# A change to a kernel

A Trainium2 kernel in raw Bass. Each change is traced through the code before it is run; then its result is given, and at the end why.

## The inputs

From the reference program:

~~~python
kernel_name = 'mk_flamingo_gated_d2_seqx_r8_606c4e'
~~~

The reference program's inputs, by name, type and shape:

~~~text
x: float32 [128, 64, 128]
ctx_1024: float32 [128, 64, 128]
mask_1x1xSxS2_ff0: float32 [1, 1, 64, 64]
mask_BxS2_bk1: bool [128, 64]
g_xattn: float32 [2]
g_ffn: float32 [2]
L0_xattn_Wq: float32 [128, 128]
L0_xattn_bq: float32 [128]
L0_xattn_Wk: float32 [128, 128]
L0_xattn_bk: float32 [128]
L0_xattn_Wv: float32 [128, 128]
L0_xattn_bv: float32 [128]
L0_xattn_Wo: float32 [128, 128]
L0_xattn_bo: float32 [128]
L0_ffn_router_w: float32 [8, 128]
L0_ffn_w_fc: float32 [8, 128, 512]
L0_ffn_b_fc: float32 [8, 512]
L0_ffn_w_proj: float32 [8, 512, 128]
L0_ffn_b_proj: float32 [8, 128]
L1_xattn_Wq: float32 [128, 128]
L1_xattn_bq: float32 [128]
L1_xattn_Wk: float32 [128, 128]
L1_xattn_bk: float32 [128]
L1_xattn_Wv: float32 [128, 128]
L1_xattn_bv: float32 [128]
L1_ffn_W1: float32 [512, 128]
L1_ffn_b1: float32 [512]
L1_ffn_W2: float32 [128, 512]
L1_ffn_b2: float32 [128]
~~~

## The kernel

This version passes the check below. Parts that the changes do not touch are left out, as marked.

~~~python
from contextlib import ExitStack
import concourse.bass as bass
from concourse import mybir
ALU = mybir.AluOpType
ACT = mybir.ActivationFunctionType
AX_X = mybir.AxisListType.X
F32 = mybir.dt.float32
F32R = mybir.dt.float32r
BF16 = mybir.dt.bfloat16
U8 = mybir.dt.uint8
U32 = mybir.dt.uint32
P = 128
BATCH, SEQ, DM = 128, 64, 128
NTOK = BATCH * SEQ
TILES = NTOK // P
QUAD = 4
SUPERS = TILES // QUAD
ST = QUAD * P
HEADS, DH = 16, 8
GROUPS = HEADS // 2
# ... lines 21 to 26 left out
EXPERTS = 8
REGION = NTOK + RT
ETILES = (2 * NTOK + EXPERTS * (RT - 1)) // RT
RW = DM + 4
SPARE = ETILES - 2 * NTOK // RT
PADDED = EXPERTS + SPARE
MAGIC = 12582912.0
HID = 512
CHUNKS = HID // P
CT = 2 * QUAD
NCH = TILES // CT
RING = 4
# ... lines 39 to 45 stand in the diff
    tokens_to, weights_to, ball, tables, ends = (g[n] for n in ("tokens_to", "weights_to", "ball", "tables", "ends"))
    wq, wk, wv, wo, bv, bo = (sb(f"a_{n}", [P, DM], F32) for n in ("wq", "wk", "wv", "wo", "bv", "bo"))
    bq, bk = (sb(f"a_{n}", [P, 1], F32) for n in ("bq", "bk"))
    mask = sb("a_mask", [P, SEQ], F32)
    ctx_in = sb("a_ctx_in", [P, CTX_RING, QUAD, DM], F32)
    diff1, var1, nmr = (sb(f"a_{n}", [P, TILES], F32) for n in ("diff1", "var1", "nmr"))
    xn = sb("a_xn", [P, 2, QUAD, DM], F32)
    xn_t = sb("a_xn_t", [P, ST], F32)
    ctx_t = sb("a_ctx_t", [P, ST], F32)
# ... lines 55 to 59 left out
    probs = sb("a_probs", [P, 4, HEADS, SEQ], F32)
    top = sb("a_top", [P, 4, HEADS], F32)
    probs_t = sb("a_probs_t", [P, 2, GROUPS, P], F32)
    rsum = sb("a_rsum", [P, HEADS], F32)
    heads = sb("a_heads", [P, HEADS, DH], F32)
    heads_t = sb("a_heads_t", [P, P], F32)
    gated = sb("a_gated", [P, QUAD, DM], F32)
    TE = [P, CT, EXPERTS]
    rw = sb("r_rw", [EXPERTS, DM], F32)
    rw_t = sb("r_rw_t", [P, EXPERTS], F32)
    bias_rows = sb("r_bias_rows", [EXPERTS * (CHUNKS + 1), P], F32)
# ... lines 71 to 73 left out
    mv = sb("r_mv", [P, TILES, 2], F32)
# ... lines 75 to 77 left out
    logits, work, order, earlier = (sb(f"r_{n}", TE, F32) for n in ("logits", "work", "order", "earlier"))
    hot = sb("r_hot", [P, 2, CT, EXPERTS], F32)
# ... lines 80 to 83 left out
    before, ones = (sb(f"r_{n}", [P, P], BF16) for n in ("before", "ones"))
    total, upto, resets = (sb(f"r_{n}", [P, EXPERTS, CT + 1], F32) for n in ("total", "upto", "resets"))
    base, count, ntile, tile_end, skip = (sb(f"r_{n}", [P, EXPERTS], F32)
# ... lines 87 to 90 left out
    wk1, wv1, bv1 = (sb(f"n_{n}", [P, DM], F32) for n in ("wk1", "wv1", "bv1"))
# ... lines 92 to 94 left out
    ps_s = ctx.enter_context(nc.psum_tensor("a_ps_s", [P, BANDS, 2, QUAD, SEQ], F32))
    ps_pt = [ctx.enter_context(nc.psum_tensor(f"a_ps_pt{j}", [P, 4, P], F32)) for j in range(2)]
    ps_1 = ctx.enter_context(nc.psum_tensor("a_ps_1", [P, QUAD, P], F32))
    ps_o = ctx.enter_context(nc.psum_tensor("a_ps_o", [P, 512], F32))
    x_in = [sem(f"x_in{n}") for n in range(len(X_LOADS))]
    raw_in = [sem(f"r_raw_in{u}") for u in range(2)]
    sent = [sem(f"r_sent{r}") for r in range(RING)]
    loaded = [sem(f"a_loaded{b}") for b in range(CTX_RING)]
    keys_out, values_out = ([sem(f"n_{n}_out{u}") for u in range(2)] for n in ("keys", "values"))
# ... lines 104 to 114 stand in the diff
     ids, ends_ready, table_step, tables_ready, padded) = (sem("r_" + n) for n in (
         "rw_in", "bias_in", "consts", "const_step", "resets_set", "mv_ready", "var2_ready", "rstd2_ready", "nmr2_ready", "row_ready",
         "x2t_ps", "x2t_sb", "l_ps", "l_sb", "small_ps", "small_sb", "hi_done", "lo_done", "weights_out", "first_pick",
         "second_pick", "ratio_ready", "cn_ps", "placed", "gate_set", "ids", "ends_ready", "table_step", "tables_ready",
         "padded"))
    (kv_in, k1_ps, k1_sb, v1_ps, v1_raw, v1_sb) = (sem("n_" + n) for n in (
        "kv_in", "k1_ps", "k1_sb", "v1_ps", "v1_raw", "v1_sb"))
    FIRST_OPS, SECOND_OPS, PLACE_OPS, GATE_OPS = 5, 8, 7, 4
    CONSTS = 10
# ... lines 124 to 132 stand in the diff
        return bank[:].rearrange("p a b -> p (a b)")
    def exps_of(t):
        return 2 * min(t + 1, TILES)
    def rows_sent(c):
        return 16 * 2 * CT * (c // RING + 1)
    def padding(eng, n, first):
        for columns, src in ((slice(0, DM), zeros[:].unsqueeze(1).broadcast_to([P, RT // P, DM])),
# ... lines 140 to 147 left out
    def _(sp):
        def load_x(n):
            first, end = X_LOADS[n]
            sp.dma_start(x_sb[:, first:end, :], x_view[:, first:end, :]).then_inc(x_in[n], 16)
        def load_ctx(n):
            if n >= CTX_RING:
                sp.wait_ge(ct_ps, n - CTX_RING + 1)
# ... lines 155 to 159 left out
        def store_values(v):
            sp.wait_ge(v1_sb, v + 1)
            sp.dma_start(g["values"][:, QUAD * v:QUAD * v + QUAD, :], values1[:, v % 2]).then_inc(values_out[v % 2], 16)
# ... lines 163 to 170 left out
        for n, name in enumerate(("g_xattn", "g_ffn")):
            sp.dma_start(tg[:, 2 * n:2 * n + 2], d[name].partition_broadcast(P)).then_inc(gates_in, 16)
        for dst, name in ((wv, "Wv"), (wo, "Wo")):
# ... lines 174 to 187 left out
        sp.dma_start(bias_rows[EXPERTS * CHUNKS:, :], d["L0_ffn_b_proj"]).then_inc(bias_in, 16)
# ... lines 189 to 226 left out
        sp.wait_ge(weights_out, 16 * EXPERTS)
# ... lines 228 to 231 left out
    def _(pool):
        pool.memset(ident[:], 0.0).then_inc(ident_step, 1)
# ... lines 234 to 239 left out
        for u in range(2):
            for r in range(2):
                column = vals[u][SEQ * r:SEQ * r + SEQ].rearrange("p t b (g w) -> p (t b g) w", w=2 * VW)
# ... lines 243 to 247 left out
        pool.tensor_scalar(bo[:], bo[:], tg[:, 0:1], None, ALU.mult).then_inc(bo_set, 1)
        pool.wait_ge(bo_set, 1)
        def routing_consts(nth):
# ... lines 251 to 263 left out
            if nth == 2:
                pool.iota(order[:], pattern=[[0, CT], [-1, EXPERTS]], base=EXPERTS, channel_multiplier=0,
# ... lines 266 to 268 left out
                pool.iota(base[:], pattern=[[REGION, EXPERTS]], base=0, channel_multiplier=0,
                          allow_small_or_imprecise_dtypes=True).then_inc(consts, 1)
                pool.iota(total[:, :, 0], pattern=[[REGION, EXPERTS]], base=0, channel_multiplier=0,
# ... lines 272 to 275 left out
                    pool.iota(every[:, :, k, DM], pattern=[[2 * P, RING * CT]], base=k, channel_multiplier=2,
                              allow_small_or_imprecise_dtypes=True).then_inc(ids, 1)
                    pool.memset(every[:, :, k, DM + 2:RW], 0.0).then_inc(ids, 1)
        for s in STEPS:
# ... lines 280 to 285 stand in the diff
                    if m == 0:
                        pool.wait_ge(consts, 2)
                    pool.tensor_tensor(rstd2[:, four], mv[:, four, 1], power[:, 0], ALU.add).then_inc(var2_ready, 1)
                    pool.wait_ge(var2_ready, m + 1)
                    pool.tensor_tensor(rstd2[:, four], rstd2[:, four], power[:, 1], ALU.pow).then_inc(rstd2_ready, 1)
                if there(t - 4, TILES) and j % 2:
                    pool.wait_ge(y_sb, t - 3)
                    if j == 1:
# ... lines 294 to 303 stand in the diff
                if j == 0 and s % 2 == 0 and RING <= c < NCH:
                    pool.wait_ge(sent[c % RING], rows_sent(c - RING))
                    pool.tensor_scalar(rows[:, c % RING, :, :, DM], rows[:, c % RING, :, :, DM],
                                       2.0 * P * CT * RING, 1.0, ALU.add, ALU.mult).then_inc(ids, 1)
# ... lines 308 to 321 left out
    @block.scalar
    def _(act):
        def spread_keys(n, heads_of):
# ... lines 325 to 335 stand in the diff
        def copy_context(n):
            act.wait_ge(ct_ps, n + 1)
            act.activation(ctx_t[:], flat(ps_1), ACT.Copy).then_inc(ct_sb, 1)
        def copy_x(n):
            act.wait_ge(xt_ps, n + 1)
            act.activation(xn_t[:], flat(ps_pt[0]), ACT.Copy).then_inc(xt_sb, 1)
        def queries(n):
            if n >= 2:
                act.wait_ge(s_ps, n * 2 - 2)
            act.wait_ge(q_ps, n + 1)
            act.activation(q_t[:, n % 2], flat(ps_pt[0]), ACT.Identity, bias=bq[:, 0:1], scale=DH ** -0.5)\
                .then_inc(q_sb, 1)
        def std(tiles, nth):
            act.wait_ge(var_ready, nth + 1)
# ... lines 350 to 356 stand in the diff
        act.wait_ge(k_ps, 1)
        spread_keys(0, (0, 1))
        copy_x(0)
# ... lines 360 to 376 stand in the diff
            act.activation(keys1[:, v % 2], band(1), ACT.Identity, bias=bk1[:, 0:1]).then_inc(k1_sb, 1)
# ... lines 378 to 387 stand in the diff
            for h in range(2):
                act.wait_ge(pt_ps, t * 2 - 3 + h)
# ... lines 390 to 396 stand in the diff
            if m // 2 >= RING:
                act.wait_ge(sent[r], rows_sent(m // 2 - RING))
            for k in ks:
                t2 = QUAD * m + k
                act.activation(rows[:, r, QUAD * (m % 2) + k, :, 0:DM],
                               x_sb[:, t2].unsqueeze(1).broadcast_to([P, 2, DM]), ACT.Identity,
                               bias=nmr2[:, t2:t2 + 1], scale=rstd2[:, t2:t2 + 1]).then_inc(row_ready, 1)
        def copy_small():
            act.wait_ge(small_ps, 2)
            act.activation(rw_t[:], ps_pt[0][:, 0, 0:EXPERTS], ACT.Copy).then_inc(small_sb, 1)
            act.activation(ball[:, :, 0:CHUNKS], ps_pt[0][:, 1, 0:EXPERTS * CHUNKS]
                           .rearrange("p (e a) -> p e a", e=EXPERTS), ACT.Copy).then_inc(small_sb, 1)
            act.activation(ball[:, :, CHUNKS], ps_pt[0][:, 1, EXPERTS * CHUNKS:EXPERTS * (CHUNKS + 1)], ACT.Copy)\
                .then_inc(small_sb, 1)
        def copy_x2(m):
# ... lines 412 to 414 left out
            act.activation(x2_t[:], ps_pt[0][:], ACT.Copy).then_inc(x2t_sb, 1)
        def high_parts(e):
# ... lines 417 to 420 left out
            act.activation(hi, raw[:, e % 2], ACT.Copy).then_inc(hi_done, 1)
# ... lines 422 to 424 left out
                act.wait_ge(gate_set, GATE_OPS * c)
            act.activation(ratio[:], diff[:], ACT.Exp).then_inc(ratio_ready, 1)
        for s in STEPS:
# ... lines 428 to 470 stand in the diff
        for e in range(1, EXPERTS, 2):
            padding_of(act, e)
    @block.tensor
    def _(pe):
        def scores(j, u):
            for t in range(2):
                for i in range(BANDS):
                    for b in range(2):
                        at = slice(P * (j + t) + SEQ * b, P * (j + t) + SEQ * b + SEQ)
                        quarter = slice(32 * i, 32 * i + 32)
                        mm = pe.matmul(ps_s[SEQ * b:SEQ * b + SEQ, i, t], q_t[quarter, u, at], spread[quarter, u, :, at],
                                       start=True, stop=True)
            return mm
        def transpose_context(n):
# ... lines 485 to 487 left out
            for k in range(QUAD):
                mm = pe.transpose(ps_1[:, k], ctx_in[:, n % CTX_RING, k, :], ident[:])
            mm.then_inc(ct_ps, 1)
        def transpose_x(n):
            pe.wait_ge(xn_ready, QUAD * n + QUAD)
            for k in range(QUAD):
                mm = pe.transpose(ps_pt[0][:, k], xn[:, n % 2, k, :], ident[:])
            mm.then_inc(xt_ps, 1)
        def keys(n):
            pe.wait_ge(ct_sb, n + 1)
            pe.matmul(flat(ps_1), wk[:], ctx_t[:], start=True, stop=True).then_inc(k_ps, 1)
        def queries(n):
            pe.wait_ge(xt_sb, n + 1)
            pe.matmul(flat(ps_pt[0]), wq[:], xn_t[:], start=True, stop=True).then_inc(q_ps, 1)
        def values(n):
            pe.wait_ge(k_sb, n * 4 + 4)
# ... lines 504 to 524 stand in the diff
        pe.wait_ge(k_in, 32)
        keys(0)
        transpose_x(0)
        pe.wait_ge(q_in, 32)
        queries(0)
        pe.wait_ge(w_in, 16 * 6)
        values(0)
        def small_transposes(t):
            pe.wait_ge(rw_in, 16)
            pe.wait_ge(bias_in, 32)
            rows_of_bias = EXPERTS * (CHUNKS + 1)
            pe.transpose(ps_pt[0][:, 0, 0:EXPERTS], rw[:], ident[0:EXPERTS, 0:EXPERTS]).then_inc(small_ps, 1)
            pe.transpose(ps_pt[0][:, 1, 0:rows_of_bias], bias_rows[:],
                         ident[0:rows_of_bias, 0:rows_of_bias]).then_inc(small_ps, 1)
        def transpose_x2(m):
# ... lines 540 to 542 left out
            for k in range(QUAD):
                mm = pe.transpose(ps_pt[0][:, k], rows[:, m // 2 % RING, QUAD * (m % 2) + k, 0, 0:DM], ident[:])
            mm.then_inc(x2t_ps, 1)
        def router(m):
# ... lines 547 to 549 left out
            for k in range(QUAD):
                at = LOGITS_AT + 32 * (m % 2) + EXPERTS * k
                mm = pe.matmul(ps_o[:, at:at + EXPERTS], x2_t[:, k], rw_t[:], start=True, stop=True)
            mm.then_inc(l_ps, 1)
        def counts(c):
            pe.wait_ge(second_pick, SECOND_OPS * c + SECOND_OPS)
            for at, sums in ((0, before), (1, ones)):
                mm = pe.matmul(ps_o[:, COUNTS_AT + 64 * at:COUNTS_AT + 64 * at + 64], sums[:],
                               chosen[:].rearrange("p t e -> p (t e)"), start=True, stop=True)
            mm.then_inc(cn_ps, 1)
        for s in STEPS:
            n, u, m = s + 1, s % 2, s - 2
            for j in range(QUAD):
                t = s * QUAD + j
                if there(t, TILES) and j % 2 == 0:
                    if j == 0:
                        pe.wait_ge(q_sb, s + 1)
                        pe.wait_ge(k_sb, s * 4 + 4)
# ... lines 568 to 578 stand in the diff
                        pe.wait_ge(placed, PLACE_OPS * min((s - 7) // 2, NCH - 1) + 2)
                    if s % 2 and there(c, NCH):
                        pe.wait_ge(l_sb, min(s - 3, SUPERS))
                        counts(c)
                    if there(s - 3, SUPERS):
                        router(s - 3)
                if there(t - 3, TILES):
                    pe.wait_ge(v_sb, (t - 3) // QUAD * 4 + 4)
                    pe.wait_ge(pt_sb, t * 2 - 4)
                    for gr in range(GROUPS):
                        for b in range(2):
                            cols = slice(2 * VW * gr, 2 * VW * gr + 2 * VW)
# ... lines 591 to 612 stand in the diff
                                              .rearrange("p j k -> p (j k)"), ident[:])
# ... lines 614 to 619 stand in the diff
                        pe.wait_ge(q_sb, 1)
# ... lines 621 to 648 stand in the diff
        def row_stats(n):
            first, end = X_LOADS[n]
            dve.wait_ge(x_in[n], 16)
            for t in range(first, end):
                dve.bn_stats(stats[:, t], x_sb[:, t]).then_inc(stats1, 1)
        def variances(tiles, nth):
            mu, df, var = mean[:, tiles], diff1[:, tiles], var1[:, tiles]
            two = stats[:, tiles]
            dve.wait_ge(stats1, tiles.stop)
            dve.tensor_tensor(mu, two[:, :, 1], two[:, :, 4], ALU.add).then_inc(step1, 1)
            dve.tensor_tensor(df, two[:, :, 1], two[:, :, 4], ALU.subtract).then_inc(step1, 1)
# ... lines 660 to 675 left out
        def wide(x):
            return x.unsqueeze(2).broadcast_to(TE)
# ... lines 678 to 691 left out
        def second_choice(c):
# ... lines 693 to 702 left out
            dve.tensor_tensor(diff[:], best[:, 1], best[:, 0], ALU.subtract).then_inc(second_pick, 1)
# ... lines 704 to 734 left out
        def gates(c):
# ... lines 736 to 746 left out
            dve.tensor_scalar(rows[:, r, :, 0, DM + 1], inv[:], tg[:, 2:3], None, ALU.mult).then_inc(gate_set, 1)
# ... lines 748 to 761 left out
        def values(s):
            if s == 0:
                dve.wait_ge(ones_set, 4)
                dve.wait_ge(w_in, 16 * 6)
            dve.wait_ge(v_ps, s + 1)
            if s >= 2:
                dve.wait_ge(o_ps, (s - 1) * QUAD)
            for b in range(2):
                for r in range(2):
                    src = ps_1[SEQ * b:SEQ * b + SEQ].rearrange("p t (g r e) -> p t g r e", r=2, e=DH)
                    bias = bv[SEQ * b:SEQ * b + SEQ].rearrange("p (g r e) -> p g r e", r=2, e=DH)
                    out = vals[s % 2][SEQ * r:SEQ * r + SEQ, :, b].rearrange("p t (g w) -> p t g w", w=2 * VW)
                    dve.tensor_tensor(out[:, :, :, VW * r:VW * r + DH], src[:, :, :, r],
                                      bias[:, :, r].unsqueeze(1).broadcast_to([SEQ, QUAD, GROUPS, DH]),
                                      ALU.add).then_inc(v_sb, 1)
        def take_logits(m):
# ... lines 778 to 780 left out
            dve.tensor_copy(logits[:, QUAD * (m % 2):QUAD * (m % 2) + QUAD].rearrange("p t e -> p (t e)"),
                            ps_o[:, LOGITS_AT + 32 * (m % 2):LOGITS_AT + 32 * (m % 2) + 32]).then_inc(l_sb, 1)
        def row_offsets(m):
            four = slice(QUAD * m, QUAD * m + QUAD)
            dve.wait_ge(rstd2_ready, m + 1)
            dve.scalar_tensor_tensor(out=nmr2[:, four], in0=mv[:, four, 0], scalar=-1.0, in1=rstd2[:, four],
                                     op0=ALU.mult, op1=ALU.mult).then_inc(nmr2_ready, 1)
        def add_bias(n):
# ... lines 789 to 791 left out
            xs = x_sb[:, QUAD * n:QUAD * n + QUAD, :]
            dve.tensor_tensor(xs, xs, bo[:].unsqueeze(1).broadcast_to([P, QUAD, DM]), ALU.add).then_inc(bo_added, 1)
        def low_parts(e):
            dve.wait_ge(hi_done, e + 1)
            own_parts = parts[:, e % 2].rearrange("p (k w) n -> p k w n", w=2)
            dve.tensor_tensor(own_parts[:, :, 1], raw[:, e % 2], own_parts[:, :, 0].bitcast(F32), ALU.subtract)\
                .then_inc(lo_done, 1)
        for s in STEPS:
            for j in range(QUAD):
# ... lines 801 to 815 stand in the diff
                        dve.wait_ge(pt_ps, t * 2 - 6)
                    dve.tensor_tensor(probs[:, j].rearrange("p (i k) q -> p i k q", i=BANDS), ps_s[:, :, j % 2],
                                      mask[:].unsqueeze(1).unsqueeze(1).broadcast_to([P, BANDS, QUAD, SEQ]),
                                      ALU.subtract).then_inc(s_sb, 1)
                if there(t - 3, TILES):
                    dve.wait_ge(o_ps, t - 2)
                    if t - 3 >= 1:
                        dve.wait_ge(ot_ps, t - 3)
                    o = ps_o[:, 0:VB].rearrange("p (h w) -> p h w", w=VW)
                    dve.reciprocal(rsum[:], o[:, :, DH]).then_inc(rsum_ready, 1)
                c = (s - 5) // 2
                if j == 1 and there(s - 3, SUPERS):
                    take_logits(s - 3)
                if j == 1 and s % 2 and there(c, NCH):
                    take_counts(c)
                if there(t - 3, TILES):
# ... lines 832 to 839 stand in the diff
                    if j == 2:
                        gates(c)
                c = (s - 4) // 2
                if s % 2 == 0 and there(c, NCH):
                    if j == 1:
# ... lines 845 to 850 stand in the diff
                    add_bias(s + 1)
                if j == 3 and s % 2 and there(s // 2, EXPERTS):
                    low_parts(s // 2)
                if there(t, TILES):
                    dve.wait_ge(s_sb, t + 1)
                    dve.tensor_reduce(top[:, j], probs[:, j], AX_X, ALU.max).then_inc(top_ready, 1)
# ... lines 857 to 865 left out
                if v is not None:
                    if v == 0:
                        dve.wait_ge(kv_in, 64)
                    dve.wait_ge(v1_ps, v + 1)
                    if v >= 2:
                        dve.wait_ge(values_out[v % 2], 16 * (v // 2))
                    dve.tensor_tensor(values1[:, v % 2],
                                      band(2 + v % 2).rearrange("p (k c) -> p k c", c=DM),
                                      bv1[:].unsqueeze(1).broadcast_to([P, QUAD, DM]), ALU.add).then_inc(v1_raw, 1)
# ... lines 875 to 882 left out
        then(dve.tensor_tensor(count[:], total[:, :, 0], base[:], ALU.subtract))
        then(dve.tensor_scalar(ntile[:], count[:], 1.0 / RT, (RT - 1.0) / RT - 0.5 + 0.5 / RT, ALU.mult, ALU.add))
        then(dve.tensor_scalar(ntile[:], ntile[:], MAGIC, MAGIC, ALU.add, ALU.subtract))
# ... lines 886 to 890 left out
        for e in range(EXPERTS):
# ... lines 892 to 906 left out
def there(n, count):
    return not isinstance(n, int) or 0 <= n < count
# ... lines 909 to 915 left out
def layer1_attention(nc, ctx, d, g, sb, sem):
    x_sb, ident, tg = g["x_sb"], g["ident"], g["tanh_gates"]
# ... lines 918 to 931 left out
    mv = sb("c_mv", [P, TILES, 2], F32)
    std = sb("c_std", [P, TILES], F32)
    xn = sb("c_xn", [P, 2, QUAD, DM], F32)
    xn_t = sb("c_xn_t", [P, ST], F32)
    q = sb("c_q", [P, ST], F32)
    ntop = sb("c_ntop", [P, 2, QUAD], F32)
    probs = sb("c_probs", [P, 2, QUAD, P], F32)
# ... lines 939 to 941 left out
    def bank(name):
        return ctx.enter_context(nc.psum_tensor(name, [P, QUAD, P], F32))
    ps_x, ps_q, ps_pt, ps_w = (bank(f"c_ps_{n}") for n in ("x", "q", "pt", "w"))
    ps_s, ps_o = ([bank(f"c_ps_{n}{u}") for u in range(2)] for n in "so")
    two_in = [sem(f"c_two_in{n}") for n in range(len(TWO_LOADS))]
    k_in, m_in, v_in = ([sem(f"c_{n}_in{u}") for u in range(2)] for n in "kmv")
# ... lines 948 to 952 left out
    (w_in, q_in, mask_cast, consts, terms, wpeak_ready, wrows_ps, wboth_ready, wpeaks_ps,
# ... lines 954 to 956 left out
     pt_ps, pt_sb, o_ps, gain_ready, x_out, stats_out, warmed) = (sem("c_" + n) for n in names)
# ... lines 958 to 966 left out
    def _(sp):
# ... lines 968 to 976 left out
        def load_values(n):
            sp.dma_start(vals[:, n % 2], g["values"][:, n * QUAD:n * QUAD + QUAD, :]).then_inc(v_in[n % 2], 16)
# ... lines 979 to 997 left out
        for n in range(2, SUPERS + 1):
# ... lines 999 to 1002 left out
            if n > 2:
                sp.wait_ge(o_ps, n - 2)
                load_values(n - 1)
    @block.gpsimd
    def _(pool):
# ... lines 1008 to 1018 left out
        pool.memset(term_q[32:33, 0:SEQ], 1.0).then_inc(terms, 1)
        pool.memset(term_q[64:65, SEQ:P], 1.0).then_inc(terms, 1)
        def add_results(n):
# ... lines 1022 to 1024 left out
            pool.tensor_tensor(x_sb[:, tiles(n)], x_sb[:, tiles(n)], two[:, n, :, 0], ALU.add).then_inc(pool_added, 1)
        def normalise(n):
            pool.wait_ge(rstd_ready, batch_of[n] + 1)
            if n >= 2:
                pool.wait_ge(xt_ps, n - 1)
            pool.tensor_tensor(xn[:, n % 2], x_sb[:, tiles(n)], mv[:, tiles(n), 0:1].broadcast_to([P, QUAD, DM]),
                               ALU.subtract).then_inc(x_less, 1)
            pool.wait_ge(x_less, n + 1)
            pool.tensor_tensor(xn[:, n % 2], xn[:, n % 2], rstd[:, tiles(n)].unsqueeze(2).broadcast_to([P, QUAD, DM]),
                               ALU.mult).then_inc(xn_ready, 1)
# ... lines 1035 to 1045 left out
    def _(act):
        act.activation(warm[:], tg[:, 0:1], ACT.Square).then_inc(warmed, 1)
# ... lines 1048 to 1050 left out
        def roots(n):
            of = slice(BATCHES[n][0] * QUAD, BATCHES[n][1] * QUAD)
            act.wait_ge(mv_ready, BATCHES[n][1] * QUAD)
            act.activation(std[:, of], mv[:, of, 1], ACT.Sqrt, bias=eps[:, 0:1]).then_inc(std_ready, 1)
        def evict_x(n):
# ... lines 1056 to 1058 left out
            act.activation(xn_t[:], ps_x[:].rearrange("p a b -> p (a b)"), ACT.Copy).then_inc(xt_sb, 1)
        def evict_q(n):
# ... lines 1061 to 1063 left out
            act.activation(q[:], ps_q[:].rearrange("p a b -> p (a b)"), ACT.Identity, bias=bq[:, 0:1]).then_inc(q_sb, 1)
# ... lines 1065 to 1071 left out
        for n in range(2):
            act.activation(w[:, n], w[:, n], ACT.Identity, scale=winv[:, n:n + 1], bias=magic[:, 0:1]).then_inc(w_rounded, 1)
        evict_x(1)
        for s in range(SUPERS + 1):
            u = s % 2
            if s >= 1:
                act.wait_ge(pt_ps, s)
                if s >= 2:
                    act.wait_ge(o_ps, s - 1)
                act.activation(probs_t[:], ps_pt[:], ACT.Identity, scale=tg[:, 1:2]).then_inc(pt_sb, 1)
            if s + 1 < SUPERS:
                evict_q(s + 1)
            if s < SUPERS:
                act.wait_ge(top_ready, s + 1)
# ... lines 1086 to 1092 left out
            if s == 1:
                for n in range(2):
                    act.wait_ge(wt_ps, n + 1)
                    act.activation(wqt[:, n], ps_w[:], ACT.Identity, bias=magic[:, 1:2]).then_inc(wt_sb, 1)
# ... lines 1097 to 1100 left out
    def _(pe):
        def transpose_x(n):
# ... lines 1103 to 1105 left out
            for k in range(QUAD):
                mm = pe.transpose(ps_x[:, k], xn[:, n % 2, k], ident[:])
            mm.then_inc(xt_ps, 1)
        def queries(n):
            pe.wait_ge(xt_sb, n + 1)
            if n >= 1:
                pe.wait_ge(q_sb, n)
            pe.matmul(ps_q[:].rearrange("p a b -> p (a b)"), wq[:], xn_t[:], start=True, stop=True).then_inc(q_ps, 1)
        def scores(n):
# ... lines 1115 to 1120 left out
            for k in range(QUAD):
                tok = slice(P * k, P * k + P)
                pe.matmul(ps_s[u][:, k], q[:, tok], keys_t[:, u, tok], start=True, stop=False)
                mm = pe.matmul(ps_s[u][:, k], term_q[:], term_k[:, u, k].rearrange("p b k -> p (b k)"),
                               start=False, stop=True)
            mm.then_inc(s_ps, 1)
        pe.wait_ge(wpeak_ready, 2)
        pe.transpose(ps_w[0:2, 0, :], wpeak[:], ident[:]).then_inc(wrows_ps, 1)
        pe.wait_ge(wboth_ready, 1)
        pe.transpose(ps_w[:, 1, 0:2], wboth[:].broadcast_to([2, P]), ident[0:2, 0:2]).then_inc(wpeaks_ps, 1)
# ... lines 1131 to 1136 left out
        for s in range(SUPERS + 1):
            u = s % 2
            if s >= 1:
                pe.wait_ge(p_ready, s * 4)
                if s >= 2:
                    pe.wait_ge(pt_sb, s - 1)
                for k in range(QUAD):
                    mm = pe.transpose(ps_pt[:, k], probs[:, 1 - u, k], ident[:])
# ... lines 1145 to 1147 left out
            if s >= 1:
# ... lines 1149 to 1152 left out
                for k in range(QUAD):
                    mm = pe.matmul(ps_o[1 - u][:, k], probs_t[:, k], vals[:, 1 - u, k], start=True, stop=True)
# ... lines 1155 to 1159 left out
            if s == 1:
                for n in range(2):
# ... lines 1162 to 1164 left out
                    for c in range(CHUNKS):
                        mm = pe.transpose(ps_w[:, c], w[:, n, c], ident[:])
# ... lines 1167 to 1250 left out
def layer1_ffn(nc, ctx, d, g, sb, sem):
    x_sb, ident, tg = g["x_sb"], g["ident"], g["tanh_gates"]
    mean, rstd = g["mean"], g["rstd"]
    ROOMS = 4
# ... lines 1255 to 1261 left out
    both = sb("d_both", [2, 1], F32)
# ... lines 1263 to 1275 left out
        def then(ins, wait=True):
# ... lines 1277 to 1291 left out
    def bank(name):
        return ctx.enter_context(nc.psum_tensor(name, [P, CHUNKS, P], F32))
# ... lines 1294 to 1304 left out
     h_scale, x_less, b2_added, t_ready, c_ready, hq_ready, y_ps, x_out, stored, warmed) = (sem("d_" + n) for n in names)
# ... lines 1306 to 1321 left out
    def _(pool):
        def normalise(n):
            if n >= ROOMS:
                pool.wait_ge(xt_ps, n - ROOMS + 1)
            four = slice(n * QUAD, n * QUAD + QUAD)
            room = xq32[:, n % ROOMS]
            pool.tensor_tensor(room, x_sb[:, four, :], mean[:, four].unsqueeze(2).broadcast_to([P, QUAD, DM]),
                               ALU.subtract).then_inc(x_less, 1)
            pool.wait_ge(x_less, n + 1)
            pool.tensor_tensor(room, room, rstd[:, four].unsqueeze(2).broadcast_to([P, QUAD, DM]),
                               ALU.mult).then_inc(n_ready, 1)
# ... lines 1333 to 1389 left out
    def _(pe):
# ... lines 1391 to 1395 left out
        def transpose_x(n):
# ... lines 1397 to 1399 left out
            for k in range(QUAD):
                mm = pe.transpose(ps_x[:, k], xq32[:, n % ROOMS, k], ident[:])
# ... lines 1402 to 1415 left out
        for s in range(SUPERS):
# ... lines 1417 to 1419 left out
            for k in range(QUAD):
                for c in range(CHUNKS):
                    mm = pe.matmul(ps_y[s % 2][:, k], hq[:, s % 2, c, P * k:P * k + P], wqt[:, 1, c],
# ... lines 1423 to 1487 left out
def experts(nc, ctx, d, g, sb, sem):
    ident = g["ident"]
# ... lines 1490 to 1492 left out
    ROWS, SETS = 6, 3
# ... lines 1494 to 1502 left out
    ps_x = ctx.enter_context(nc.psum_tensor("e_ps_x", [P, NR, P], F32))
    ps_h = [ctx.enter_context(nc.psum_tensor(f"e_ps_h{n}", [P, RT], F32)) for n in range(CHUNKS)]
    ps_y = [ctx.enter_context(nc.psum_tensor(f"e_ps_y{n}", [P, RT], F32)) for n in range(2)]
    ps_r = ctx.enter_context(nc.psum_tensor("e_ps_r", [P, NR, P], F32))
    names = ("xt_ps", "xt_hi", "xt_lo", "h_ps", "h_sb", "h_hi", "h_lo", "h_used", "yt_sb", "yr_ps", "to_ready", "y_sb")
    (xt_ps, xt_hi, xt_lo, h_ps, h_sb, h_hi, h_lo, h_used, yt_sb, yr_ps, to_ready, y_sb) = (sem("e_" + n) for n in names)
# ... lines 1509 to 1511 left out
    with nc.Block() as block:
# ... lines 1513 to 1548 left out
        def _(act):
            for t in range(-2, ETILES + 1):
# ... lines 1551 to 1573 left out
                if there(last, ETILES):
# ... lines 1575 to 1577 left out
                    for r in range(NR):
                        act.activation(y[:, last % 2, r], ps_r[:, r], ACT.Copy,
                                       scale=rows_in[:, last % ROWS, r, DM + 1:DM + 2]).then_inc(y_sb, 1)
# ... lines 1581 to 1584 left out
        def _(pe):
            for t in range(-2, ETILES + 1):
# ... lines 1587 to 1608 left out
                for c in range(CHUNKS):
# ... lines 1610 to 1613 left out
                    if c == 0:
                        if there(m, ETILES):
# ... lines 1616 to 1618 left out
                            for r in range(NR):
                                mm = pe.transpose(ps_x[:, r], rows_in[:, m % ROWS, r, 0:DM], ident[:])
                            mm.then_inc(xt_ps, 1)
                        if there(last, ETILES):
# ... lines 1623 to 1625 left out
                            for r in range(NR):
                                mm = pe.transpose(ps_r[:, r], yt[:, P * r:P * r + P], ident[:])
# ... lines 1628 to 1656 left out
def scales_on_dve(dve, g, room, nth, tiles):
    stats, mean, rstd = (g[n][:, tiles] for n in ("stats", "mean", "rstd"))
# ... lines 1659 to 1681 left out
def flamingo(nc, d, stages=None):
    with ExitStack() as whole:
        g = {
            "x_sb": whole.enter_context(nc.sbuf_tensor("x_sb", [P, TILES, DM], F32)),
            "stats": whole.enter_context(nc.sbuf_tensor("stats", [P, TILES, 6], F32)),
            "mean": whole.enter_context(nc.sbuf_tensor("mean", [P, TILES], F32)),
            "rstd": whole.enter_context(nc.sbuf_tensor("rstd", [P, TILES], F32)),
            "ext": whole.enter_context(nc.sbuf_tensor("ext", [P, 2, TILES], F32)),
            "wscale": whole.enter_context(nc.sbuf_tensor("wscale", [P, 2], F32)),
            "ident": whole.enter_context(nc.sbuf_tensor("ident", [P, P], F32)),
            "tanh_gates": whole.enter_context(nc.sbuf_tensor("tanh_gates", [P, 4], F32)),
            "ball": whole.enter_context(nc.sbuf_tensor("ball", [P, EXPERTS, CHUNKS + 1], F32)),
            "tables": whole.enter_context(nc.sbuf_tensor("tables", [1, 2, ETILES], U32)),
            "ends": whole.enter_context(nc.sbuf_tensor("ends", [1, EXPERTS], U32)),
# ... lines 1696 to 1700 left out
        for group in stages or STAGES:
            with ExitStack() as shared:
                def sb(name, shape, dt):
                    return shared.enter_context(nc.sbuf_tensor(name, shape, dt))
                def sem(name):
                    group_sems.append(nc.alloc_semaphore(name=name))
                    return group_sems[-1]
# ... lines 1708 to 1733 left out
~~~

## The check

Each version is built for the chip and then run in the instruction-level simulator with its race detector on. The run must end, and the outputs must be finite and agree with the reference within bounds. A version can fail by a data race, a semaphore race, a deadlock, NaN or inf, wrong values, a read of memory that it has not written, or a refusal by the build. The simulator fills memory that was never written with NaN and refuses most reads of bytes that still belong to an earlier tile.

## Change 1, to the kernel above

~~~diff
--- before.py
+++ after.py
@@ -39,7 +39,7 @@
 CTX_RING = 4
 FIRST = 3 * QUAD
 X_LOADS = [(t, t + QUAD) for t in range(0, FIRST, QUAD)] + [(t, t + 13) for t in range(FIRST, TILES, 13)]
-LOGITS_AT, COUNTS_AT = 256, 320
+TURN_AT, LOGITS_AT, COUNTS_AT = 144, 272, 336
 def layer0(nc, ctx, d, g, sb, sem):
     x_sb, stats, ident, tg = g["x_sb"], g["stats"], g["ident"], g["tanh_gates"]
     mean, rstd = g["mean"], g["rstd"]
@@ -104,11 +104,11 @@
     (gates_in, q_in, k_in, w_in, ident_step, gates_ready, bq_set, own_set, stats1, step1, var_ready, std_ready,
      rstd_ready, nmr_ready, vals_set, ones_set, mask_set, bo_set, xn_ready, bo_added, xt_ps, ct_ps, xt_sb, ct_sb, q_ps,
      k_ps, q_sb, k_sb, v_ps, v_sb, s_ps, s_sb, top_ready, shifted, pt_ps, pt_sb, o_ps, rsum_ready, o_sb, ot_ps, ot_sb,
-     y_ps, y_sb, x_out, stats2) = (sem("a_" + n) for n in (
+     y_sb, x_out, stats2) = (sem("a_" + n) for n in (
          "gates_in", "q_in", "k_in", "w_in", "ident_step", "gates_ready", "bq_set", "own_set", "stats1", "step1",
          "var_ready", "std_ready", "rstd_ready", "nmr_ready", "vals_set", "ones_set", "mask_set", "bo_set", "xn_ready",
          "bo_added", "xt_ps", "ct_ps", "xt_sb", "ct_sb", "q_ps", "k_ps", "q_sb", "k_sb", "v_ps", "v_sb", "s_ps", "s_sb",
-         "top_ready", "shifted", "pt_ps", "pt_sb", "o_ps", "rsum_ready", "o_sb", "ot_ps", "ot_sb", "y_ps", "y_sb",
+         "top_ready", "shifted", "pt_ps", "pt_sb", "o_ps", "rsum_ready", "o_sb", "ot_ps", "ot_sb", "y_sb",
          "x_out", "stats2"))
     (rw_in, bias_in, consts, const_step, resets_set, mv_ready, var2_ready, rstd2_ready, nmr2_ready, row_ready, x2t_ps, x2t_sb, l_ps,
      l_sb, small_ps, small_sb, hi_done, lo_done, weights_out, first_pick, second_pick, ratio_ready, cn_ps, placed, gate_set,
@@ -124,9 +124,12 @@
     ctx_view = d["ctx_1024"].rearrange("(a b) s c -> (b s) a c", b=2)
     x_view = d["x"].rearrange("(a b) s c -> (b s) a c", b=2)
     STEPS = range(0, SUPERS + 6)
+    NEXT_SLOTS = (65, 66, 67, 69, 70, 71, 74, 75, 76, 78, 79, 80, 81, 82, 83, 84)
     SCATTER_LAG = 23
     def next_of(t):
-        return t - TILES - 1 if TILES < t <= TILES + SUPERS else None
+        return NEXT_SLOTS.index(t) if t in NEXT_SLOTS else None
+    context1 = (ctx_t, xn_t)
+    turn = ps_o[:, TURN_AT:TURN_AT + P]
     def band(i):
         return ps_s[:, i].rearrange("p t k q -> p (t k q)")
     def flat(bank):
@@ -280,6 +283,10 @@
             for j in range(QUAD):
                 t = s * QUAD + j
                 m = s - 2
+                if there(t, TILES):
+                    pool.wait_ge(top_ready, t + 1)
+                    pool.tensor_tensor(probs[:, j], probs[:, j], top[:, j].unsqueeze(2).broadcast_to([P, HEADS, SEQ]),
+                                       ALU.subtract).then_inc(shifted, 1)
                 if there(m, SUPERS) and j == 0:
                     four = slice(QUAD * m, QUAD * m + QUAD)
                     pool.wait_ge(mv_ready, QUAD * m + QUAD)
@@ -294,10 +301,6 @@
                         pool.wait_ge(bo_added, s)
                     xs = x_sb[:, t - 5:t - 3, :]
                     pool.tensor_tensor(xs, xs, gated[:, j - 1:j + 1], ALU.add).then_inc(x_out, 1)
-                if there(t, TILES):
-                    pool.wait_ge(top_ready, t + 1)
-                    pool.tensor_tensor(probs[:, j], probs[:, j], top[:, j].unsqueeze(2).broadcast_to([P, HEADS, SEQ]),
-                                       ALU.subtract).then_inc(shifted, 1)
                 if s == 1:
                     routing_consts(j)
                 c = s // 2 - 1
@@ -325,11 +328,11 @@
             for k in heads_of:
                 act.activation(spread[:, n % 2, k], flat(ps_1), ACT.Identity,
                                bias=own_bk[:, k:k + 1], scale=own[:, k:k + 1]).then_inc(k_sb, 1)
-        def normalise(n):
+        def normalise(n, ks):
             act.wait_ge(nmr_ready, 1 if n < FIRST // QUAD else 2)
             if n >= 2:
                 act.wait_ge(xt_ps, n - 1)
-            for k in range(QUAD):
+            for k in ks:
                 t = QUAD * n + k
                 act.activation(xn[:, n % 2, k], x_sb[:, t], ACT.Identity, bias=nmr[:, t:t + 1], scale=rstd[:, t:t + 1])\
                     .then_inc(xn_ready, 1)
@@ -350,7 +353,7 @@
             act.activation(var1[:, tiles], var1[:, tiles], ACT.Sqrt).then_inc(std_ready, 1)
         std(slice(0, FIRST), 0)
         copy_context(0)
-        normalise(0)
+        normalise(0, range(QUAD))
         act.wait_ge(q_in, 32)
         act.activation(bq[:], bq[:], ACT.Copy, scale=DH ** -0.5).then_inc(bq_set, 1)
         act.wait_ge(own_set, 2)
@@ -360,17 +363,21 @@
         spread_keys(0, (2, 3))
         act.wait_ge(bq_set, 1)
         queries(0)
-        normalise(1)
+        normalise(1, range(QUAD))
         act.wait_ge(gates_in, 32)
         act.activation(tg[:], tg[:], ACT.Tanh).then_inc(gates_ready, 1)
         act.wait_ge(gates_ready, 1)
         def tanh_values(v):
             act.wait_ge(v1_raw, v + 1)
             act.activation(values1[:, v % 2], values1[:, v % 2], ACT.Tanh).then_inc(v1_sb, 1)
+        def next_context(v):
+            act.wait_ge(ct_ps, SUPERS + v + 1)
+            if v >= 2:
+                act.wait_ge(v1_ps, v - 1)
+            else:
+                act.wait_ge(v_ps, SUPERS)
+            act.activation(context1[v % 2][:], band(0), ACT.Copy).then_inc(ct_sb, 1)
         def next_keys(v):
-            act.wait_ge(ct_ps, SUPERS + v + 1)
-            act.wait_ge(v1_ps, v) if v else act.wait_ge(v_ps, SUPERS)
-            act.activation(ctx_t[:], band(0), ACT.Copy).then_inc(ct_sb, 1)
             act.wait_ge(k1_ps, v + 1)
             if v >= 2:
                 act.wait_ge(keys_out[v % 2], 16 * (v // 2))
@@ -378,10 +385,10 @@
             if v:
                 tanh_values(v - 1)
         def gate(t, j):
-            act.wait_ge(y_ps, t - 3)
+            act.wait_ge(o_ps, t - 2)
             if t - 4 >= 4:
                 act.wait_ge(x_out, t // 2 - 3)
-            act.activation(gated[:, j], ps_pt[1][:, 1, :], ACT.Identity, scale=tg[:, 0:1]).then_inc(y_sb, 1)
+            act.activation(gated[:, j], turn, ACT.Identity, scale=tg[:, 0:1]).then_inc(y_sb, 1)
         def exponentials(t, j):
             if t - 2 >= 2:
                 act.wait_ge(o_ps, t - 3)
@@ -390,7 +397,7 @@
                 act.activation(probs_t[:, j % 2, 4 * h:4 * h + 4, :], ps_pt[h][:], ACT.Exp).then_inc(pt_sb, 1)
         def copy_heads(t):
             act.wait_ge(ot_ps, t - 2)
-            act.activation(heads_t[:], ps_pt[1][:, 0, :], ACT.Copy).then_inc(ot_sb, 1)
+            act.activation(heads_t[:], turn, ACT.Copy).then_inc(ot_sb, 1)
         def token_rows(m, ks):
             act.wait_ge(nmr2_ready, m + 1)
             r = m // 2 % RING
@@ -428,43 +435,46 @@
             n, m = s + 1, s - 2
             for j in range(QUAD):
                 t = s * QUAD + j
-                if j == 0 and there(s + 2, SUPERS):
-                    normalise(s + 2)
-                if j == 2 and there(n, SUPERS):
-                    act.wait_ge(k_ps, n + 1)
-                    spread_keys(n, (0, 1))
-                if j == 3 and there(n, SUPERS):
-                    spread_keys(n, (2, 3))
                 if there(t - 4, TILES):
                     gate(t, j)
                 if there(t - 2, TILES):
                     exponentials(t, j)
                 if j == 0 and there(n, SUPERS):
-                    copy_x(n)
                     copy_context(n)
-                if j == 1 and there(n, SUPERS):
-                    queries(n)
                 if there(t - 3, TILES):
                     copy_heads(t)
+                if j == 0 and there(n, SUPERS):
+                    copy_x(n)
                 if j == 0 and s == 0:
                     std(slice(FIRST, TILES), 1)
-                if j == 1 and s % 2 and there(s // 2, EXPERTS):
+                if j == 0 and s % 2 and there(s // 2, EXPERTS):
                     high_parts(s // 2)
-                if j == 2 and s == 1:
+                if j == 0 and there(s + 2, SUPERS):
+                    normalise(s + 2, (0, 1))
+                if j == 1 and s == 1:
                     copy_small()
-                if j == 1 and there(m, SUPERS):
-                    token_rows(m, (0, 1))
+                if j == 1 and there(n, SUPERS):
+                    act.wait_ge(k_ps, n + 1)
+                    spread_keys(n, range(QUAD))
+                if j == 2 and there(n, SUPERS):
+                    queries(n)
                 if j == 2 and there(m, SUPERS):
-                    token_rows(m, (2, 3))
+                    token_rows(m, range(QUAD))
                 if j == 3 and there(m, SUPERS):
                     copy_x2(m)
                 c = (s - 4) // 2
                 if j == 3 and s % 2 == 0 and there(c, NCH):
                     second_weights(c)
+                if j == 3 and there(s + 2, SUPERS):
+                    normalise(s + 2, (2, 3))
+                if t == TILES:
+                    next_context(0)
                 v = next_of(t)
                 if v is not None:
                     if v == 0:
                         act.wait_ge(kv_in, 64)
+                    if v + 1 < SUPERS:
+                        next_context(v + 1)
                     next_keys(v)
         tanh_values(SUPERS - 1)
         act.wait_ge(ends_ready, 1)
@@ -504,21 +514,23 @@
             for k in range(QUAD):
                 mm = pe.matmul(ps_1[:, k], ctx_t[:, P * k:P * k + P], wv[:], start=True, stop=True)
             mm.then_inc(v_ps, 1)
-        def next_keys_values(v):
+        def next_context(v):
             n = SUPERS + v
             pe.wait_ge(loaded[n % CTX_RING], 16 * (n // CTX_RING) + 16)
             pe.wait_ge(ct_sb, n) if v else pe.wait_ge(s_sb, TILES)
             for k in range(QUAD):
                 mm = pe.transpose(band(0)[:, P * k:P * k + P], ctx_in[:, n % CTX_RING, k, :], ident[:])
             mm.then_inc(ct_ps, 1)
-            pe.wait_ge(ct_sb, n + 1)
+        def next_keys_values(v):
+            pe.wait_ge(ct_sb, SUPERS + v + 1)
             if v:
                 pe.wait_ge(k1_sb, v)
-            pe.matmul(band(1), wk1[:], ctx_t[:], start=True, stop=True).then_inc(k1_ps, 1)
+            pe.matmul(band(1), wk1[:], context1[v % 2][:], start=True, stop=True).then_inc(k1_ps, 1)
             if v >= 2:
                 pe.wait_ge(v1_raw, v - 1)
             for k in range(QUAD):
-                mm = pe.matmul(band(2 + v % 2)[:, P * k:P * k + P], ctx_t[:, P * k:P * k + P], wv1[:], start=True, stop=True)
+                mm = pe.matmul(band(2 + v % 2)[:, P * k:P * k + P], context1[v % 2][:, P * k:P * k + P], wv1[:],
+                               start=True, stop=True)
             mm.then_inc(v1_ps, 1)
         pe.wait_ge(ident_step, 2)
         transpose_context(0)
@@ -568,11 +580,11 @@
                     if t >= 2:
                         pe.wait_ge(s_sb, t)
                     scores(j, u).then_inc(s_ps, 1)
-                if there(t - 4, TILES):
-                    pe.wait_ge(ot_sb, t - 3)
-                    pe.matmul(ps_pt[1][:, 1, :], heads_t[:], wo[:], start=True, stop=True).then_inc(y_ps, 1)
                 if t - 4 >= 0:
                     pe.wait_ge(o_sb, min(t - 3, TILES))
+                    pe.wait_ge(ot_sb, min(t - 3, TILES))
+                if t - 5 >= 0:
+                    pe.wait_ge(y_sb, min(t - 4, TILES))
                 if j == 1:
                     c = (s - 5) // 2
                     if s >= 7:
@@ -591,22 +603,23 @@
                             mm = pe.matmul(ps_o[SEQ * b:SEQ * b + SEQ, cols],
                                            probs_t[:, (j + 1) % 2, gr, SEQ * b:SEQ * b + SEQ],
                                            vals[(t - 3) // QUAD % 2][:, (j + 1) % 4, b, cols], start=True, stop=True)
+                if there(t - 4, TILES):
+                    mm = pe.matmul(turn, heads_t[:], wo[:], start=True, stop=True)
+                if there(t - 3, TILES + 1):
                     mm.then_inc(o_ps, 1)
                 if there(t - 2, TILES):
                     pe.wait_ge(shifted, t - 1)
                     if t - 2 >= 1:
                         pe.wait_ge(pt_sb, t * 2 - 4)
-                    if j == 1 and there(n, SUPERS):
+                    if (j == 1 or t == 2) and there(n, SUPERS):
                         pe.wait_ge(xt_sb, n + 1)
-                    if j == 2 and there(n, SUPERS):
+                    if j == 2 and s == 1:
+                        pe.wait_ge(small_sb, 3)
+                    if j == 3 and there(n, SUPERS):
                         pe.wait_ge(q_sb, n + 1)
-                    if j == 3 and s == 1:
-                        pe.wait_ge(small_sb, 3)
                     if j == 0 and there(s - 3, SUPERS):
                         pe.wait_ge(x2t_sb, s - 2)
                     for h in range(2):
-                        if h == 1 and there(t - 4, TILES):
-                            pe.wait_ge(y_sb, t - 3)
                         for k in range(4):
                             mm = pe.transpose(ps_pt[h][:, k, :],
                                               probs[:, (j + 2) % 4, 8 * h + 2 * k:8 * h + 2 * k + 2]
@@ -614,6 +627,12 @@
                         mm.then_inc(pt_ps, 1)
                 if j == 0 and there(n, SUPERS):
                     transpose_context(n)
+                if there(t - 3, TILES):
+                    if there(t - 4, TILES):
+                        pe.wait_ge(y_sb, t - 3)
+                    pe.wait_ge(o_sb, t - 2)
+                    pe.transpose(turn, heads[:].rearrange("p h e -> p (h e)"), ident[:]).then_inc(ot_ps, 1)
+                if j == 0 and there(n, SUPERS):
                     if t - 2 >= 0:
                         pe.wait_ge(pt_sb, t * 2 - 3)
                     else:
@@ -621,28 +640,25 @@
                     transpose_x(n)
                 if j == 1 and there(n, SUPERS):
                     keys(n)
-                    if t - 2 >= 0:
-                        pe.wait_ge(pt_sb, t * 2 - 3)
-                    queries(n)
-                if j == 2 and s == 1:
+                if j == 1 and s == 1:
                     pe.wait_ge(pt_sb, t * 2 - 3)
                     small_transposes(t)
+                if j == 2 and there(n, SUPERS):
+                    pe.wait_ge(pt_sb, t * 2 - 3)
+                    queries(n)
                 if j == 3 and there(n, SUPERS):
                     values(n)
                 if j == 3 and there(m, SUPERS):
                     pe.wait_ge(pt_sb, exps_of(t - 2) - 1)
                     transpose_x2(m)
-                if there(t - 3, TILES):
-                    pe.wait_ge(pt_sb, exps_of(t - 2))
-                    if there(t - 4, TILES):
-                        pe.wait_ge(y_sb, t - 3)
-                    pe.wait_ge(o_sb, t - 2)
-                    pe.transpose(ps_pt[1][:, 0, :], heads[:].rearrange("p h e -> p (h e)"), ident[:])\
-                        .then_inc(ot_ps, 1)
+                if t == TILES:
+                    next_context(0)
                 v = next_of(t)
                 if v is not None:
                     if v == 0:
                         pe.wait_ge(kv_in, 64)
+                    if v + 1 < SUPERS:
+                        next_context(v + 1)
                     next_keys_values(v)
     @block.vector
     def _(dve):
@@ -801,15 +817,7 @@
                 t = s * QUAD + j
                 if j == 0 and there(s, SUPERS):
                     values(s)
-                if there(t - 5, TILES) and j % 2 == 0:
-                    dve.wait_ge(x_out, t // 2 - 2)
-                    for k in range(2):
-                        dve.bn_stats(stats[:, t - 6 + k], x_sb[:, t - 6 + k]).then_inc(stats2, 1)
                 m = s - 2
-                if j == 0 and there(m, SUPERS):
-                    dve.wait_ge(stats2, QUAD * m + QUAD)
-                    for k in range(QUAD):
-                        dve.bn_aggr(mv[:, QUAD * m + k], stats[:, QUAD * m + k]).then_inc(mv_ready, 1)
                 if there(t, TILES):
                     dve.wait_ge(s_ps, s * 2 + j // 2 + 1)
                     if t >= 4:
@@ -832,8 +840,14 @@
                     dve.wait_ge(rsum_ready, t - 2)
                     dve.tensor_tensor(heads[:], o[:, :, 0:DH], rsum[:].unsqueeze(2).broadcast_to([P, HEADS, DH]),
                                       ALU.mult).then_inc(o_sb, 1)
-                if j == 1 and there(m, SUPERS):
-                    row_offsets(m)
+                if there(t - 5, TILES) and j % 2 == 0:
+                    dve.wait_ge(x_out, t // 2 - 2)
+                    for k in range(2):
+                        dve.bn_stats(stats[:, t - 6 + k], x_sb[:, t - 6 + k]).then_inc(stats2, 1)
+                if j == 0 and there(m, SUPERS):
+                    dve.wait_ge(stats2, QUAD * m + QUAD)
+                    for k in range(QUAD):
+                        dve.bn_aggr(mv[:, QUAD * m + k], stats[:, QUAD * m + k]).then_inc(mv_ready, 1)
                 if s % 2 and there(c, NCH):
                     if j == 1:
                         places(c)
@@ -845,6 +859,8 @@
                         first_choice(c)
                     if j == 2:
                         second_choice(c)
+                if j == 1 and there(m, SUPERS):
+                    row_offsets(m)
                 if j == 2 and s == 0:
                     add_bias(0)
                 if j == 3 and there(s + 1, SUPERS):
~~~

### Trace

1. Hunks in order.
- Constants: `turn` takes ps_o columns 144 to 271, logits 272 to 335, counts 336 to 463.
- `y_ps` is removed. `NEXT_SLOTS` remaps `next_of`, and `context1 = (ctx_t, xn_t)` is added.
- Pool: the `shifted` subtract moves to the head of the step.
- ACT: `normalise` is split by `ks`, and `next_context` is split from `next_keys`. `gate` and `copy_heads` read `turn`, and `gate` waits on `o_ps`. The loop is reordered.
- PE: `next_context` is split off. The `wo` matmul writes `turn` under `o_ps`, and the heads transpose writes `turn` earlier in the step. The ps_pt[0] waits move, and `queries` moves to j=2.
- DVE: `bn_stats`, `bn_aggr` and `row_offsets` move later.

2. Layout. The heads occupy `2*VW*GROUPS` columns. VW is left out, but `o[:, :, DH]` needs VW≥9, and 16·9=144 equals TURN_AT. 336+128=464≤512. All regions lie in the single bank of ps_o.

3. The bank rule. The Trainium skill, page "PSUM — Partial Sum Buffer", states that two different engines on one bank and quadrant collide, at disjoint columns too, and also when both only read. ScalarE did not touch ps_o in the printed old code. It now does so twice per step, so each ScalarE access is placed against PE and DVE below.

4. `o_ps` count. The increment at step t gives t-2, for t=3..66. At t=67, `there(64, 65)` holds, `mm` is the `wo` matmul, and the value is 65. `gate(67)` waits for 65, which is met.

5. `gate(t)` against DVE at step t.
- ACT runs `act.wait_ge(o_ps, t - 2)` and then reads `turn`.
- DVE runs `dve.wait_ge(o_ps, t - 2)`, `dve.wait_ge(ot_ps, t - 3)`, and then `dve.reciprocal(rsum[:], o[:, :, DH])` out of ps_o.
- At t=4 both are released by `o_ps`=2. `ot_ps`=1 came from PE in step 3, and ACT's `x_out` wait starts only at t=8.
- Does DVE wait on `y_sb` or on a later ACT count? Its printed waits are `s_ps` 3 and `pt_ps` t*2-6=2, both from earlier PE steps, plus `o_ps`, `ot_ps` and `rsum_ready`. None follows `gate(4)`.
- Does `gate` wait on `o_sb` or `rsum_ready`? It does not.
- The ScalarE read of columns 144–271 and the VectorE reads of columns 0–143 cover all four quadrants of one bank, start from the same increment and have no order. This repeats for t=4..66. On the chip it is a bank collision. Both accesses are reads, so a detector that tracks only writes would let it through.

6. PE writes against ACT reads.
- The block of ps_o matmuls at t follows `pe.wait_ge(ot_sb, min(t - 3, TILES))`. `copy_heads(t-1)` brings `ot_sb` to t-3, so that read is finished.
- It also follows `pe.wait_ge(y_sb, min(t - 4, TILES))`. `gate(t-1)` gives t-4.
- The heads transpose waits on `y_sb` t-3, which is `gate(t)`, and on `o_sb` t-2, which is the DVE multiply at t. `copy_heads(t)` waits on `ot_ps` t-2.
- `router` and `counts` at j=1 stand after the same waits. At t=68 the `y_sb` wait is min(64,64)=64, given by `gate(67)`.
- These pairs are all ordered.

7. PE writes against DVE reads.
- `take_logits` and `take_counts` precede the multiply that raises `o_sb`, so for t≤66 the transpose's `o_sb` wait covers them.
- After t=67 only `router` and `counts` write ps_o, under unchanged waits.

8. `copy_heads(t)` against DVE. Its transpose follows `o_sb` t-2. DVE's next ps_o read waits on `o_ps` t-1, which follows `ot_sb` t-2. The waits inside `take_logits` are left out. It stands after that reciprocal's wait in program order, so `copy_heads` has the bank alone. At t=69 and later, ACT no longer reads ps_o.

9. ps_pt[0] users.
- j=0: `transpose_x(n)` waits on `pt_sb` 2t-3, and the j=1 transposes wait on `xt_sb` n+1.
- s=0: t=1 has no transposes, and `t == 2` adds the `xt_sb` wait.
- j=2: `queries` waits on `pt_sb` 2t-3, and j=3 waits on `q_sb` n+1.
- `small_transposes` at t=5 is followed by the `small_sb` 3 wait at t=6.
- ps_pt[1] no longer holds heads or y, so the dropped `y_sb` and `pt_sb` waits protect nothing that remains there.

10. Cycles within a step.
- ACT order at t is gate (`o_ps`), exponentials (`pt_ps`), copy_context (`ct_ps`), copy_heads (`ot_ps`), copy_x (`xt_ps`). PE raises these in the same order.
- `normalise(s+2, (2, 3))` at j=3 of step s completes `xn_ready` 4n+4 before `transpose_x(s+2)` at step s+1, j=0. Its `xt_ps` n-1 wait was met earlier.
- `spread_keys(n)` writes `spread[:, n % 2]` at j=1, one slot earlier than before. The last readers are the scores at s-1, j=2, and PE increments since then, awaited by ACT, follow them.
- `keys(n)` overwrites ps_1 after `ct_sb` n+1.

11. Pool and DVE reorder.
- Pool at t waits on `top_ready` t+1, which is raised at the end of DVE's step t.
- DVE at even t needs `x_out` t//2-2, which Pool raises at t-1. At t=6 the value 1 comes from t=5.
- `row_offsets(m)` at j=1 needs `rstd2_ready`. Pool gives it at j=0, after `top_ready` and `mv_ready`, both from DVE at j=0.
- `token_rows` at j=2 follows. No cycle forms.

12. Next-layer pipeline.
- PE `next_context(0)` at t=64 waits on `s_sb` 64. ACT copies into ctx_t after `v_ps` 16, and `ct_sb` becomes 17.
- At t=65, PE `next_context(1)` waits on `ct_sb` 17. ACT writes xn_t after `ct_ps` 18, which comes after `queries(15)` on PE.
- `next_keys_values(v)` waits on `ct_sb` 17+v.
- ACT's `next_context(v+1)` waits on `v1_ps` v, the last reader of that buffer.
- The last slot, 84, lies within 22·4=88 steps, and v=15 adds no further context.
- The SP lines that order `load_ctx` against the stores are left out. If load n+1 stood behind a store of v, that could block, but no printed line shows it. `load_ctx(n)` needs only `ct_ps` n-3.

13. Weighing. Every write-against-read pair in the printed lines is ordered, and no cycle is found. The one open place is step 5, where ScalarE and VectorE read the ps_o bank together from t=4 with no semaphore between them. The Trainium skill counts this as a collision. The reordering elsewhere is careful, however, and both accesses are reads of disjoint columns, with no write in flight: `pe.wait_ge(y_sb, t - 3)` and `pe.wait_ge(o_sb, t - 2)` hold the next write back. The check counts a PSUM bank conflict among its data races, and this pair is unordered on every schedule. The forecast is a data race on ps_o, with a pass as the alternative if read-read pairs go unreported.

Verdict before the run: it fails with a data race (chance of passing: 42 in 100).

### Result

The version failed with a data race.

~~~text
PsumBankConflict: PSUM bank conflict (core 0): DVE READ(a_ps_o) and the earlier Activation READ(a_ps_o) both use PSUM bank 7, partitions 0-31, and nothing orders them: the earlier instruction is Activation instruction #36 and engine DVE is only synchronized with Activation instructions through #33.
Prior Instruction I-1147 : ACT Activation wait:S[a_o_ps]>=2 out=[dt.float32@a_gated_set:[[512, 128], [1, 128]]] in=[dt.float32@a_ps_o_set+144:[[512, 128], [1, 128]], 0, dt.float32@tanh_gates_set:[[4, 128], [1, 1]], 0] func=ActivationFunctionType.Identity  update:S[a_y_sb]++1
Current Instruction I-6338 : DVE Reciprocal wait:S[a_ot_ps]>=1 out=[dt.float32@a_rsum_set:[[16, 128], [1, 16]]] in=[dt.float32@a_ps_o_set+8:[[512, 128], [9, 16]]]  update:S[a_rsum_ready]++1
  Fi
~~~

## Trying a fix

Step 5 found this: Activation #36, awaiting `a_o_ps`>=2, is `gate(4)`; DVE I-6338 is the reciprocal, synchronized only through #33. A repair can order the reads; making `gate` await `o_sb` also covers the multiply, `take_logits` and `take_counts`. The message is cut at its end.

~~~diff
--- before.py
+++ after.py
@@ -387,4 +387,5 @@
         def gate(t, j):
             act.wait_ge(o_ps, t - 2)
+            act.wait_ge(o_sb, min(t - 2, TILES))
             if t - 4 >= 4:
                 act.wait_ge(x_out, t // 2 - 3)
~~~

`o_sb` t-2 follows every DVE read of `ps_o` at step t, and the next such read follows PE's `y_sb` wait for `gate(t)`. The cap gives 64 at t=67, where `o_ps` 65 still guards the product. A cycle would need DVE to await ACT's same step before its multiply; no printed line does. Left-out waits and a second hidden fault remain risks, but a pass is likely. Chance of passing: 85 in 100.

The patched version passed the check.

The run confirms that ordering `gate` behind `o_sb` clears the reported conflict with no deadlock; the patched version was not run on a chip. It cures the fault. It gives up the overlap of `gate(t)` with the reciprocal and multiply of `heads`. A `y_sb` wait of t-3 before DVE's reciprocal could also order the pair, but is untried. That `take_logits` and `take_counts` raise no further wait on ACT rests partly on left-out lines.

## Why change 1 failed

The rule comes from the Trainium skill, page "PSUM — Partial Sum Buffer": two engines must not use one bank and quadrant unordered, even for reads of disjoint columns.

Before the change `gate` read `ps_pt[1][:, 1, :]`, a separate PSUM tensor, so in the printed lines ScalarE never met DVE's reciprocal in `ps_o`.

On a chip. A chip would be harmed when the reads overlap: the page reports status 1004 and wrong read data for ScalarE against VectorE reads. This kernel on a chip: not run.

The trace in hindsight. Step 5 decided it, naming the reported pair at t=4.

False in step 5: `s_ps` 3 and `pt_ps` 2 "both from earlier PE steps". `scores` increments at t=0, 2, 4, so value 3 comes from step 4 itself. The list also omits `v_ps` 2 in `values(1)`. Neither follows `gate(4)`, so the finding stands.

False in step 10: "one slot earlier than before". Heads (2, 3) moved from j=3 to j=1, two slots.

The first result settles the doubt of steps 5 and 13: read-read pairs are reported. The step of 9 in I-6338 confirms step 2's inferred VW. The patched version's pass agrees with the orders found in steps 6 to 8.

Steps 2, 8 and 12 rested partly on left-out lines.

To carry over. When a change moves a PSUM region into a bank that another engine already reads or writes, list every access to that bank by engine. Then find an order, direct or through other engines, between every two accesses by different engines that share a quadrant, read against read included. Waiting on the same producer count does not by itself order two engines with each other.
